# A change to a kernel

A Trainium2 kernel in raw Bass. Each change is traced through the code before it is run; then its result is given, and at the end why.

## The inputs

The reference program's inputs, by name, type and shape:

~~~text
x: float32 [4, 1024, 1024]
fside_BxSxS_0: float32 [4, 1024, 1024]
cond_512: float32 [4, 256]
L0_cond_w: float32 [1024]
L0_cond_u: float32 [1024]
L0_ffn_weight: float32 [1024, 1024]
L0_ffn_bias: float32 [1024]
~~~

## The kernel

This version passes the check below.

~~~python
from contextlib import ExitStack
import concourse.bass as bass
from concourse import mybir
from concourse.alu_op_type import AluOpType as ALU
P = 128
F32 = mybir.dt.float32
F16 = mybir.dt.float16
BF16 = mybir.dt.bfloat16
ACT = mybir.ActivationFunctionType
AX = mybir.AxisListType
E30 = 10686474581524.463
CAP = 30.0
DEN_MIN = 1e-8
LN_BIAS = 2.0 ** -60
S_MIN = 2.0 ** -40
HI_SCALE = 2.0 ** -4
LO_GAIN = 2.0 ** 14
SIGN = 0.5
TINY = 2.0 ** -126
TINY_GAIN = 2.0 ** 24
SEED = 2
def bi_wkv_binary_ffn(nc, x, k, cond, w, u, weight, bias, out):
    B, T, C = x.shape
    CT = C // P
    TT = T // P
    H = 512
    NH = T // H
    TH = H // P
    N = B * CT
    LAG = CT + 1
    TD = cond.shape[1]
    LAST = N - CT
    NO = 4
    SOON = N - 6
    NX = 3
    PLAIN = range(TT // 2 + 1, TT)
    assert T == C and NH == 2 and CT == 8 and N == 32
    MORE = {19: 23, 20: 25, 21: 28, 22: 30, 23: 32, 24: 32, 25: 36, 26: 39, 27: 42, 28: 45}
    def made(n):
        return 0 if n < LAG else 2 * LAST if n > N - 4 else MORE.get(n, 2 * (n - LAG + 1))
    CLEARED = {23: 32, 25: 35, 26: 38, 27: 41, 28: 44, 29: 47}
    def cleared(n):
        if n < LAG or n >= N - 2:
            return 0 if n < LAG else 2 * LAST
        return CLEARED.get(n, made(n) if made(n) == made(n - 1) else made(n) - 1)
    copied = {u - 1: n for n in range(N) for u in range(cleared(n - 1), cleared(n))}
    copied[2 * LAST - 1] = N - 2
    copied[4 * CT - 1] = LAST
    copied[4 * CT + 1] = LAST + 2
    added = []
    for m in range(LAST):
        n = copied[2 * m + 1] + 1
        while added.count(n) >= (2 if n >= N - 4 else 1) or added and n < added[-1]:
            n += 1
        added.append(n)
    assert added[-1] < N
    def summed(n):
        return [m for m in range(LAST) if added[m] == n]
    def tile_of(a, n):
        return a.rearrange("b (q p) (c f) -> b c p q f", p=P, f=P)[n // CT, n % CT]
    with ExitStack() as ctx:
        def sb(name, shape, dt=F32):
            return ctx.enter_context(nc.sbuf_tensor(name, shape, dt))
        def ps(name, shape, dt=F32):
            return ctx.enter_context(nc.psum_tensor(name, shape, dt))
        def sem(name):
            return ctx.enter_context(nc.semaphore(name))
        k_nat = [sb(f"k_nat{p}", [P, TT, P]) for p in range(2)]
        x_nat = [sb(f"x_nat{p}", [P, TT, P]) for p in range(NX)]
        pair = [sb(f"pair{p}", [P, 2, T]) for p in range(2)]
        ek = [a[:, 0, :] for a in pair]
        ekv = [a[:, 1, :] for a in pair]
        euk = [sb(f"euk{p}", [P, T]) for p in range(2)]
        own = [sb(f"own{p}", [P, T]) for p in range(2)]
        rec = [sb(f"rec{p}", [P, T]) for p in range(2)]
        wkv = [sb(f"wkv{p}", [P, T]) for p in range(2)]
        y_fm = [sb(f"y_fm{p}", [P, T]) for p in range(2)]
        o_nat = [sb(f"o_nat{p}", [P, TT, P]) for p in range(NO)]
        x_end = sb("x_end", [P, TT - 2, C])
        orow = sb("orow", [P, C])
        y_start = sb("y_start", [P, 2])
        acts = sb("acts", [P, 2, 2 * CT, T], F16)
        sgn = sb("sgn", [P, CT, C], F16)
        w_nat = y_fm
        junk = o_nat[2][:, :, :].rearrange("p q f -> p (q f)")
        park = [acts[:, 0, i, :].bitcast(F32) for i in range(CT)]
        s_nat = [o_nat[p][:, 0:TT // 2, :].rearrange("p q f -> p (q f)").bitcast(F16) for p in range(2)]
        ident = sb("ident", [P, P])
        ident16 = sb("ident16", [P, P], F16)
        rows = sb("rows", [3 * CT, P])
        wub = sb("wub", [P, 3 * CT])
        cond4 = sb("cond4", [B, TD])
        csum = sb("csum", [B, 1])
        ecs = sb("ecs", [P, B])
        tf1 = sb("tf1", [P, B])
        tf = sb("tf", [P, B])
        half = sb("half", [P, B])
        gain = sb("gain", [P, B])
        ew = sb("ew", [P, CT])
        eew = sb("eew", [P, CT])
        dec = sb("dec", [P, N])
        onem = sb("onem", [P, N])
        scl = sb("scl", [P, N])
        back = sb("back", [P, N])
        ucol = sb("ucol", [P, N])
        bcol = sb("bcol", [P, N])
        asum = sb("asum", [P, CT])
        oscale = sb("oscale", [P, N])
        lnb = sb("lnb", [P, 1])
        two = sb("two", [P, 1])
        tiny = sb("tiny", [P, 1])
        cap = sb("cap", [P, 1])
        lscl = sb("lscl", [P, N])
        iscl = sb("iscl", [P, N])
        capped = sb("capped", [P, N])
        kT = ps("kT", [P, T])
        sT = ps("sT", [P, T])
        prod = ps("prod", [P, NH, H])
        yT = ps("yT", [P, TH, P])
        cols = ps("cols", [P, H])
        cols_ps = cols[:, 0:2 * N].rearrange("p (a n) -> p a n", a=2)
        dec_ps, back_ps = cols_ps[:, 0, :], cols_ps[:, 1, :]
        wT = prod[:, 0, :].bitcast(F16).rearrange("p (c f) -> p c f", c=CT)
        wub_ps = yT[:, :, :].rearrange("p q f -> p (q f)")[:, 0:3 * CT]
        csum_ps = prod[:, 1, 0:B]
        s_par, s_cond, s_id, s_rows, s_wub, s_csum, s_every, s_ew, s_eew, s_ecs, s_const, s_ucol, s_dve, s_osc, s_gain = (
            sem(a) for a in ("s_par", "s_cond", "s_id", "s_rows", "s_wub", "s_csum", "s_every", "s_ew", "s_eew", "s_ecs",
                             "s_const", "s_ucol", "s_dve", "s_osc", "s_gain"))
        k_in, w_in, num_in = ([sem(f"{a}{p}") for p in range(2)] for a in ("k_in", "w_in", "num_in"))
        x_in = [sem(f"x_in{p}") for p in range(NX)]
        k_first = [sem(f"k_first{i}") for i in range(NH)]
        s_head, s_scl, s_lscl, s_capped = (sem(a) for a in ("s_head", "s_scl", "s_lscl", "s_capped"))
        o_out = [sem(f"o_out{p}") for p in range(NO)]
        x_out = [sem(f"x_out{b}") for b in range(B - 1)]
        t_in = {j: sem(f"t_in{j}") for j in PLAIN}
        t_out = [sem(f"t_out{q}") for q in range(TT)]
        b_in = [sem(f"b_in{q}") for q in range(TT)]
        s_tail, s_plain, s_soon = sem("s_tail"), sem("s_plain"), sem("s_soon")
        st = {a: sem("d_" + a) for a in (
            "kT", "below", "expE", "expU", "sig", "sT", "clamp", "val", "own", "Fd", "Fn", "starts", "yd", "yn", "den",
            "ln", "rec", "chk", "two", "inv", "gate", "base", "hi", "hib", "lo",
            "prod", "ev", "yT", "yc", "abs", "sgn", "wT", "wTc", "orow", "orow_sb", "early", "early_sb", "soon", "nat", "weighed", "joined", "scaled", "whole",
            "res", "prior_hi", "prior_hib", "prior_lo", "last_den", "last_ln", "last_rec", "last_chk", "last_inv", "last_gate",
            "last_base", "last_hi", "last_hib", "last_lo")}
        def seed(eng, *steps):
            for a in steps:
                eng.sem_inc(st[a], SEED)
        def done(eng, a, n):
            eng.wait_ge(st[a], n + 1 + SEED)
        def k_landed(eng, n):
            eng.wait_ge(k_in[n % 2], (n - 1 if n % 2 else n - 2) * 8 + 16)
        def landed(eng, sems, n, p):
            eng.wait_ge(sems[p], (n - p) * 8 + 16)
        def x_landed(eng, n):
            eng.wait_ge(x_in[n % NX], n // NX * 16 + 16)
        def flags(n):
            return dict(wt=int(n < CT), nxt=int(n + 1 < N), nxt3=int(n + 3 < N),
                        mid=int(1 <= n), low=int(2 <= n), late=int(LAG <= n))
        def run(step):
            for n in range(N):
                step(n, n % 2, **flags(n))
        yT_flat = yT[:, :, :].rearrange("p q f -> p (q f)")
        bank = [kT[:, 0:H], kT[:, H:T], prod[:, 0, :], yT_flat, prod[:, 1, :], cols[:, :], sT[:, H:T], sT[:, 0:H]]
        park_bank = [prod[:, 0, :], prod[:, 1, :], prod[:, 0, :], yT_flat, prod[:, 1, :], prod[:, 0, :], yT_flat,
                     prod[:, 1, :]]
        def made_in(u):
            return yT_flat if u == 4 * CT else prod[:, u % 2, :]
        def time_half(i):
            return slice(H, T) if i == 0 else slice(0, H)
        def x_of(n):
            return x_end[:, n - SOON, :].rearrange("p (q f) -> p q f", q=TT) if n >= SOON else x_nat[n % NX][:, :, :]
        def o_tail(j):
            if 3 <= j < TT - 2:
                return x_end[:, j - 3, :]
            if j == TT - 1:
                return x_end[:, 3, :]
            a = x_nat[(j + 2) % NX] if j < 3 else k_nat[0]
            return a[:, :, :].rearrange("p q f -> p (q f)")
        def rows_of(j):
            q = (j + TT // 2) % TT
            return slice(q * P, (q + 1) * P)
        def natural(a, j):
            return a[B - 1, rows_of(j), :]
        block = ctx.enter_context(nc.Block())
        @block.sync
        def _(sp):
            for i, a in enumerate((w, u, bias)):
                sp.dma_start(rows[i * CT:(i + 1) * CT, :], a.rearrange("(c p) -> c p", p=P)).then_inc(s_par, 16)
            sp.dma_start(cond4[:, :], cond).then_inc(s_cond, 16)
            sp.wait_ge(s_par, 48)
            sp.wait_ge(s_cond, 16)
            sp.dma_start(k_nat[1][:, :, :], tile_of(k, 1)).then_inc(k_in[1], 16)
            def load_x(n):
                sp.dma_start(x_nat[n % NX][:, :, :], tile_of(x, n)).then_inc(x_in[n % NX], 16)
            def load_tail(j):
                sp.wait_ge(b_in[j], 16)
                sp.dma_start(o_tail(j), natural(out, j)).then_inc(t_in[j], 16)
            def fill(b, q):
                t = slice(q * P, (q + 1) * P)
                sp.dma_start(out[b, t, :], x[b, t, :]).then_inc(x_out[b], 16)
            def fill_last(j):
                sp.dma_start(natural(out, j), natural(x, j)).then_inc(t_out[j], 16)
            load_x(0)
            load_x(1)
            def step(n, p, wt, nxt, nxt3, mid, low, late):
                if wt:
                    done(sp, "sgn", n - 2)
                    done(sp, "abs", n - 2)
                    sp.dma_start(w_nat[p][:, :], weight.rearrange("(o p) i -> o p i", p=P)[n])\
                      .then_inc(w_in[p], 16)
                if n == 0:
                    load_x(2)
                if nxt3:
                    done(sp, "kT", n + 1)
                    sp.dma_start(k_nat[1 - p][:, :, :], tile_of(k, n + 3)).then_inc(k_in[1 - p], 16)
                if mid and n + 2 < SOON:
                    done(sp, "sT", n - 1)
                    load_x(n + 2)
                if 4 <= n < 10:
                    sp.dma_start(x_of(SOON + n - 4), tile_of(x, SOON + n - 4)).then_inc(s_soon, 16)
                if n == N - 2:
                    done(sp, "sT", N - 4)
                    load_tail(5)
                    done(sp, "kT", N - 2)
                    load_tail(6)
                if n == N - 1:
                    done(sp, "sT", N - 3)
                    load_tail(7)
                if 1 <= n <= 3 * TT:
                    fill((n - 1) // TT, (n - 1) % TT)
                if 1 <= n <= TT:
                    fill_last(n - 1)
            run(step)
            for j in PLAIN:
                for h in range(NH):
                    done(sp, "res", 2 * j + h)
                    if j == TT - 1:
                        sp.dma_start(natural(out, j)[:, h * H:(h + 1) * H], o_tail(j)[:, h * H:(h + 1) * H])\
                          .then_inc(s_plain, 16)
                if j < TT - 1:
                    sp.dma_start(natural(out, j), o_tail(j)).then_inc(s_plain, 16)
            sp.wait_ge(s_plain, 16 * len(PLAIN) + 16)
            for p in range(NO):
                sp.wait_ge(o_out[p], 16 * len(range(p, LAST, NO)))
            sp.wait_ge(s_tail, 16 * (TT - len(PLAIN)))
        @block.gpsimd
        def _(pool):
            seed(pool, "chk", "inv", "base", "lo")
            pool.memset(ident[:, :], 1.0).then_inc(s_id, 1)
            pool.wait_ge(s_id, 1)
            pool.affine_select(out=ident[:, :], in_=ident[:, :], compare_op=ALU.is_equal, fill=0.0, base=0,
                               pattern=[[-1, P]], channel_multiplier=1).then_inc(s_id, 1)
            def low_half(n, p):
                done(pool, "hib", n)
                pool.tensor_tensor(acts[:, 1, n % (2 * CT), :], wkv[p][:, :], rec[p][:, :], ALU.subtract)\
                    .then_inc(st["lo"], 1)
            def biases(j):
                pool.wait_ge(t_out[j], 16)
                pool.dma_start(natural(out, j), bias.unsqueeze(0).to_broadcast([P, C]), accum_op=ALU.add)\
                    .then_inc(b_in[j], 16)
            def store(m):
                done(pool, "yc", 2 * m + 1)
                pool.wait_ge(x_out[m // CT], 16 * TT)
                pool.dma_start(tile_of(out, m), o_nat[m % NO][:, :, :], accum_op=ALU.add)\
                    .then_inc(o_out[m % NO], 16)
            def step(n, p, wt, nxt, nxt3, mid, low, late):
                W, R = wkv[1 - p][:, :], rec[1 - p][:, :]
                if mid:
                    done(pool, "yn", n - 1)
                    pool.dma_start(ekv[1 - p], own[1 - p][:, :], accum_op=ALU.add).then_inc(num_in[1 - p], 16)
                if 3 <= n < TT + 3:
                    biases(n - 3)
                ready = summed(n)
                if ready:
                    done(pool, "val", n)
                    store(ready[0])
                if mid:
                    done(pool, "rec", n - 1)
                    done(pool, "lo", n - 3)
                    pool.tensor_tensor(W, euk[1 - p][:, :], R, ALU.mult).then_inc(st["chk"], 1)
                for m in ready[1:]:
                    store(m)
                first = n % CT == 1 or n == N - 1
                if low and first:
                    low_half(n - 2, p)
                if mid:
                    done(pool, "two", n - 1)
                    pool.tensor_tensor(W, W, R, ALU.mult).then_inc(st["inv"], 1)
                if low and not first:
                    low_half(n - 2, p)
                if n == N - 1:
                    done(pool, "yn", n)
                    pool.dma_start(ekv[p], own[p][:, :], accum_op=ALU.add).then_inc(num_in[p], 16)
                if mid:
                    done(pool, "gate", n - 1)
                    landed(pool, num_in, n - 1, 1 - p)
                    pool.tensor_tensor(W, W, ekv[1 - p], ALU.mult).then_inc(st["base"], 1)
            run(step)
            def join(i):
                j, o = TT // 2 + i // 2, slice(i % 2 * H, (i % 2 + 1) * H)
                pool.tensor_tensor(park[i], park[i], orow[:, o], ALU.mult).then_inc(st["weighed"], 1)
                pool.wait_ge(st["weighed"], i - 1)
                pool.wait_ge(t_in[j], 16)
                pool.tensor_tensor(o_tail(j)[:, o], o_tail(j)[:, o], park[i], ALU.add).then_inc(st["joined"], 1)
            pool.wait_ge(st["last_base"], 2)
            pool.wait_ge(st["orow_sb"], 1)
            pool.wait_ge(st["early_sb"], CT)
            join(2)
            for j in range(TT - len(PLAIN)):
                join(3 + j)
                done(pool, "res", 2 * j + 1)
                pool.wait_ge(b_in[j], 16)
                pool.dma_start(natural(out, j), o_tail(j), accum_op=ALU.add).then_inc(s_tail, 16)
        @block.tensor
        def _(pe):
            seed(pe, "kT", "sT", "prod", "yT", "wT")
            def turn(dst, src, what, one):
                for q in range(src):
                    ins = pe.transpose(dst(q), what(q), one)
                return ins
            def k_turn(n, p):
                k_landed(pe, n)
                done(pe, "own", n - 1)
                turn(lambda q: kT[:, q * P:(q + 1) * P], TT, lambda q: k_nat[p][:, q, :],
                     ident[:, :]).then_inc(st["kT"], 1)
            def s_turn(n):
                if n < SOON:
                    done(pe, "sig", n)
                else:
                    pe.wait_ge(st["soon"], n - SOON + 1)
                done(pe, "gate", n - 1)
                turn(lambda q: sT[:, q * P:(q + 1) * P], TT, lambda q: x_of(n)[:, q, :],
                     ident[:, :]).then_inc(st["sT"], 1)
            def product(u, tiles):
                m, h = u // 2, u % 2
                for c in tiles:
                    for part, view in enumerate((sgn[:, :, :], sgn[:, :, :].bitcast(BF16))):
                        ins = pe.matmul(made_in(u), view[:, c, m % CT * P:m % CT * P + P],
                                        acts[:, part, m // CT % 2 * CT + c, h * H:(h + 1) * H],
                                        start=(part == 0 and c == 0), stop=(part == 1 and c == CT - 1))
                return ins
            def part(u, lo, hi):
                done(pe, "lo", u // (2 * CT) * CT + hi - 1)
                product(u, range(lo, hi))
            def rest(u):
                done(pe, "lo", u // (2 * CT) * CT + CT - 1)
                product(u, range(CT - 1, CT)).then_inc(st["prod"], 1)
            def unit(u):
                done(pe, "lo", u // (2 * CT) * CT + CT - 1)
                done(pe, "ev", u - 2)
                product(u, range(CT)).then_inc(st["prod"], 1)
            def turned(u):
                if 0 <= u < 2 * LAST:
                    done(pe, "ev", u)
                    done(pe, "yc", u - 1)
                    turn(lambda q: yT[:, q, :], TH,
                         lambda q: y_fm[u // 2 % 2][:, u % 2 * H + q * P:u % 2 * H + (q + 1) * P],
                         ident[:, :]).then_inc(st["yT"], 1)
            def begun(i):
                done(pe, "lo", N - 6)
                across(TT + i, park_bank[i], range(CT - 5), True, False)
                done(pe, "lo", N - 5)
                across(TT + i, park_bank[i], range(CT - 5, CT - 4), False, True).then_inc(st["early"], 1)
            def across(v, dst, tiles, begin, end):
                for c in tiles:
                    for part, view in enumerate((sgn[:, :, :], sgn[:, :, :].bitcast(BF16))):
                        ins = pe.matmul(dst, acts[:, part, LAST // CT % 2 * CT + c, rows_of(v // 2)],
                                        view[:, c, v % 2 * H:(v % 2 + 1) * H],
                                        start=(begin and part == 0 and c == tiles[0]),
                                        stop=(end and part == 1 and c == tiles[-1]))
                return ins
            pe.wait_ge(s_id, 2)
            pe.wait_ge(s_par, 48)
            pe.transpose(wub_ps, rows[:, :], ident[0:3 * CT, 0:3 * CT]).then_inc(s_rows, 1)
            pe.wait_ge(s_csum, 1)
            pe.matmul(csum_ps, csum[:, 0:1].to_broadcast([B, P]), ident[0:B, 0:B], start=True, stop=True)\
              .then_inc(s_every, 1)
            for i in range(NH):
                pe.wait_ge(k_first[i], 16)
                for q in range(i * TH, (i + 1) * TH):
                    ins = pe.transpose(kT[:, q * P:(q + 1) * P], k_nat[0][:, q, :], ident[:, :])
                ins.then_inc(s_head if i == 0 else st["kT"], 1)
            def step(n, p, wt, nxt, nxt3, mid, low, late):
                if n >= N - 2:
                    s_turn(n - 1)
                if n == N - 2:
                    done(pe, "ev", 2 * LAST - 2)
                    begun(0)
                    k_turn(n + 1, 1 - p)
                    turned(2 * LAST - 1)
                    begun(1)
                    pe.wait_ge(st["early_sb"], 1)
                    begun(2)
                    done(pe, "yc", 2 * LAST - 1)
                    begun(3)
                    pe.wait_ge(st["early_sb"], 2)
                    begun(4)
                    pe.wait_ge(st["early_sb"], 3)
                    begun(5)
                if n == N - 1:
                    pe.wait_ge(st["early_sb"], 4)
                    begun(6)
                    pe.wait_ge(st["early_sb"], 5)
                    begun(7)
                if n >= N - 2:
                    return
                units = list(range(made(n - 1), made(n)))
                sooner = N - 6 <= n
                if sooner:
                    s_turn(n - 1)
                first = n % CT == 1 and n >= LAG
                ahead = n == LAST
                split = units[0:3 if n == LAST + 1 else 2] if first else ()
                if first and n != LAST + 1:
                    done(pe, "ev", units[0] - 2)
                    part(units[0], 0, CT - 1)
                elif units and not first:
                    unit(units[0])
                if mid and not sooner:
                    s_turn(n - 1)
                if ahead:
                    turned(made(n) - 1)
                    for u in (made(n) + 1, made(n) + 2):
                        part(u, 0, CT - 2)
                if nxt:
                    k_turn(n + 1, 1 - p)
                if ahead:
                    done(pe, "yc", made(n) - 1)
                    part(made(n), 0, CT - 2)
                    for u in range(made(n), made(n) + 3):
                        part(u, CT - 2, CT - 1)
                if first and n != LAST + 1:
                    done(pe, "ev", units[1] - 2)
                    part(units[1], 0, CT - 1)
                if first:
                    rest(units[0])
                if n == LAST + 1:
                    rest(units[1])
                    rest(units[2])
                    turned(units[0])
                    unit(units[3])
                    turned(units[1])
                    units = ()
                if n == LAST + 2:
                    turned(units[0] - 2)
                for u in units[0:1]:
                    turned(u - 1)
                for u in units[1:]:
                    if u in split:
                        rest(u)
                    else:
                        unit(u)
                    turned(u - 1)
                if wt:
                    done(pe, "sgn", n)
                    done(pe, "wTc", n - 1)
                    turn(lambda c: wT[:, c, :], CT, lambda c: s_nat[p][:, c * P:(c + 1) * P],
                         ident16[:, :]).then_inc(st["wT"], 1)
                if not wt and not late:
                    done(pe, "wTc", CT - 1)
                    pe.wait_ge(s_osc, 1)
                    turn(lambda c: prod[:, c // TH, c % TH * P:(c % TH + 1) * P], CT,
                         lambda c: oscale[:, LAST + c:LAST + c + 1].to_broadcast([P, P]),
                         ident[:, :]).then_inc(st["orow"], 1)
                    pe.wait_ge(st["orow_sb"], 1)
            run(step)
            done(pe, "own", N - 1)
            done(pe, "lo", N - 4)
            for v in (0, 1):
                across(v, bank[v], range(CT - 3), True, False)
            pe.wait_ge(st["early_sb"], 6)
            across(2, bank[2], range(CT - 3), True, False)
            pe.wait_ge(st["early_sb"], 7)
            across(3, bank[3], range(CT - 3), True, False)
            s_turn(N - 1)
            pe.wait_ge(st["early_sb"], 8)
            across(4, bank[4], range(CT - 3), True, False)
            done(pe, "lo", N - 3)
            for v in range(5):
                across(v, bank[v], range(CT - 3, CT - 2), False, False)
            done(pe, "yd", N - 1)
            across(5, bank[5], range(CT - 2), True, False)
            pe.wait_ge(st["last_gate"], 1)
            across(6, bank[6], range(CT - 2), True, False)
            def ended(v, lo):
                across(v, bank[v % TT], range(lo, CT), v >= TT, True).then_inc(st["nat"], 1)
            pe.wait_ge(st["prior_lo"], 1)
            pe.wait_ge(st["last_lo"], 1)
            for v in range(5):
                ended(v, CT - 2)
            pe.wait_ge(st["last_gate"], 2)
            across(7, bank[7], range(CT - 2), True, False)
            for v in range(5, TT):
                ended(v, CT - 2)
            pe.wait_ge(st["prior_lo"], 2)
            pe.wait_ge(st["last_lo"], 2)
            for v in range(TT, 2 * TT):
                done(pe, "res", v - TT)
                ended(v, CT - 4)
        @block.scalar
        def _(act):
            seed(act, "below", "expE", "expU", "sig", "ln", "rec", "two", "hi", "hib", "ev", "yc", "abs", "sgn", "wTc")
            for i in range(NH):
                act.dma_start(k_nat[0][:, i * TH:(i + 1) * TH, :], tile_of(k, 0)[:, i * TH:(i + 1) * TH, :])\
                   .then_inc(k_first[i], 16)
            act.preload_act_table_set("natural_log_exp_and_others")
            act.wait_ge(s_wub, 1)
            act.activation(ew[:, :], wub[:, 0:CT], ACT.Exp).then_inc(s_ew, 1)
            act.wait_ge(s_ew, 1)
            act.activation(eew[:, :], ew[:, :], ACT.Exp, scale=-1.0).then_inc(s_eew, 1)
            act.wait_ge(s_every, 1)
            act.activation(ecs[:, :], csum_ps, ACT.Exp, scale=-1.0).then_inc(s_ecs, 1)
            def exps(n, p):
                done(act, "kT", n)
                done(act, "den", n - 2)
                act.activation(ek[p], kT[:, :], ACT.Relu, scale=-1.0, bias=cap[:, 0:1]).then_inc(st["below"], 1)
                act.wait_ge(s_capped, 1)
                done(act, "below", n - 1)
                act.activation(ek[p], ek[p], ACT.Exp, scale=-1.0, bias=capped[:, n:n + 1]).then_inc(st["expE"], 1)
                act.activation(euk[p][:, :], kT[:, :], ACT.Exp, bias=ucol[:, n:n + 1])\
                   .then_inc(st["expU"], 1)
            def evac(u):
                m, h = u // 2, u % 2
                act.wait_ge(s_osc, 1)
                done(act, "prod", u)
                if u >= 4:
                    done(act, "yT", u - 4)
                act.activation(y_fm[m % 2][:, h * H:(h + 1) * H], made_in(u), ACT.Identity,
                               scale=oscale[:, m:m + 1], bias=bcol[:, m:m + 1]).then_inc(st["ev"], 1)
            def y_copy(u):
                m, h = u // 2, u % 2
                if h == 0 and m >= NO:
                    act.wait_ge(o_out[m % NO], m // NO * 16)
                done(act, "yT", u)
                act.copy(o_nat[m % NO][:, h * TH:(h + 1) * TH, :], yT[:, :, :]).then_inc(st["yc"], 1)
            def clear(lo, hi):
                for u in range(lo, hi):
                    evac(u)
                    if u >= 1:
                        y_copy(u - 1)
            def inverse(n, p):
                done(act, "den", n)
                done(act, "lo", n - 2)
                act.activation(rec[p][:, :], euk[p][:, :], ACT.Ln, bias=lnb[:, 0:1]).then_inc(st["ln"], 1)
                done(act, "ln", n)
                act.activation(rec[p][:, :], rec[p][:, :], ACT.Exp, scale=-1.0).then_inc(st["rec"], 1)
            def halves(n, p):
                if n >= 2 * CT:
                    done(act, "prod", n // CT * 2 * CT - 2 * CT - 1)
                high = acts[:, 0, n % (2 * CT), :]
                act.mul(high, wkv[p][:, :], 1.0 / LO_GAIN).then_inc(st["hi"], 1)
                done(act, "hi", n)
                act.mul(rec[p][:, :], high, LO_GAIN).then_inc(st["hib"], 1)
            def early_out(i):
                act.wait_ge(st["early"], i + 1)
                act.copy(park[i], park_bank[i]).then_inc(st["early_sb"], 1)
            act.wait_ge(s_const, 5)
            act.wait_ge(s_ucol, 2)
            act.wait_ge(s_head, 1)
            act.activation(ek[0][:, 0:H], kT[:, 0:H], ACT.Exp)
            done(act, "kT", 0)
            act.activation(ek[0][:, H:T], kT[:, H:T], ACT.Exp).then_inc(st["expE"], 1)
            act.activation(euk[0][:, :], kT[:, :], ACT.Exp, bias=ucol[:, 0:1]).then_inc(st["expU"], 1)
            act.dma_start(k_nat[0][:, :, :], tile_of(k, 2)).then_inc(k_in[0], 16)
            act.wait_ge(s_scl, 1)
            act.activation(lscl[:, :], scl[:, :], ACT.Ln).then_inc(s_lscl, 1)
            act.wait_ge(s_lscl, 1)
            act.activation(iscl[:, :], lscl[:, :], ACT.Exp, scale=-1.0).then_inc(s_lscl, 1)
            def step(n, p, wt, nxt, nxt3, mid, low, late):
                if mid:
                    inverse(n - 1, 1 - p)
                if n == LAST + 2:
                    y_copy(4 * CT + 1)
                if n == N - 2:
                    clear(cleared(n - 1), cleared(n))
                if n == N - 1:
                    early_out(4)
                    early_out(5)
                if low:
                    done(act, "base", n - 2)
                    halves(n - 2, p)
                sooner = cleared(n - 1) if n == LAST + 2 else min(made(n - 1), cleared(n - 1) + 1)
                if not wt and not late:
                    done(act, "abs", CT - 1)
                    act.wait_ge(s_gain, 1)
                    for b in range(B):
                        ins = act.activation(oscale[:, b * CT:(b + 1) * CT], asum[:, :], ACT.Identity,
                                             scale=gain[:, b:b + 1])
                    ins.then_inc(s_osc, 1)
                if n == LAST:
                    y_copy(4 * CT - 1)
                if late and n < N - 2:
                    clear(cleared(n - 1), sooner)
                if mid:
                    done(act, "chk", n - 1)
                    act.activation(wkv[1 - p][:, :], wkv[1 - p][:, :], ACT.Identity,
                                   scale=-HI_SCALE * LO_GAIN, bias=two[:, 0:1]).then_inc(st["two"], 1)
                if n == N - 2:
                    early_out(0)
                    y_copy(2 * LAST - 1)
                if n == N - 1:
                    early_out(6)
                    early_out(7)
                if LAST + 1 < n < N - 2:
                    clear(sooner, min(sooner + 1, cleared(n)))
                    sooner += 1
                if nxt:
                    exps(n + 1, 1 - p)
                if n == N - 2:
                    for i in (1, 2, 3):
                        early_out(i)
                if late:
                    later = max(sooner, min(cleared(n), made(n - 1) + 1))
                    if n == LAST + 1:
                        evac(4 * CT)
                        evac(4 * CT + 1)
                        y_copy(4 * CT)
                        evac(4 * CT + 2)
                    elif n < N - 2:
                        clear(sooner, later)
                if wt:
                    landed(act, w_in, n, p)
                    done(act, "abs", n - 1)
                    act.activation(junk, w_nat[p][:, :], ACT.Abs, accum_out=asum[:, n:n + 1])\
                       .then_inc(st["abs"], 1)
                    done(act, "wT", n - 2)
                    act.activation(s_nat[p], w_nat[p][:, :], ACT.Sign, scale=TINY_GAIN, bias=tiny[:, 0:1])\
                       .then_inc(st["sgn"], 1)
                if p == 0 and n < SOON:
                    for i in range(2):
                        x_landed(act, n + i)
                        act.activation(x_of(n + i), x_of(n + i), ACT.Sigmoid).then_inc(st["sig"], 1)
                    act.preload_act_table_set("natural_log_exp_and_others")
                if n in (11, 13, 15):
                    for i in range(n - 11, n - 9):
                        act.wait_ge(s_soon, 16 * (N - SOON))
                        act.activation(x_of(SOON + i), x_of(SOON + i), ACT.Sigmoid).then_inc(st["soon"], 1)
                    act.preload_act_table_set("natural_log_exp_and_others")
                if wt:
                    done(act, "wT", n)
                    act.mul(sgn[:, :, n * P:(n + 1) * P], wT, SIGN).then_inc(st["wTc"], 1)
                if not wt and not late:
                    act.wait_ge(st["orow"], 1)
                    act.copy(orow[:, 0:H], prod[:, 0, :])
                    act.copy(orow[:, H:C], prod[:, 1, :]).then_inc(st["orow_sb"], 1)
                if late and n < N - 2 and n != LAST + 1:
                    clear(later, cleared(n))
            run(step)
            def last_inverse(i):
                t = time_half(i)
                act.wait_ge(st["last_den"], i + 1)
                act.activation(rec[1][:, t], euk[1][:, t], ACT.Ln, bias=lnb[:, 0:1]).then_inc(st["last_ln"], 1)
                act.wait_ge(st["last_ln"], i + 1)
                act.activation(rec[1][:, t], rec[1][:, t], ACT.Exp, scale=-1.0).then_inc(st["last_rec"], 1)
            def last_halves(i):
                t = time_half(i)
                high = acts[:, 0, (N - 1) % (2 * CT), t]
                act.wait_ge(st["last_base"], i + 1)
                act.mul(high, wkv[1][:, t], 1.0 / LO_GAIN).then_inc(st["last_hi"], 1)
                act.wait_ge(st["last_hi"], i + 1)
                act.mul(rec[1][:, t], high, LO_GAIN).then_inc(st["last_hib"], 1)
            def prior_halves(i):
                t = time_half(i)
                high = acts[:, 0, (N - 2) % (2 * CT), t]
                done(act, "base", N - 2)
                act.mul(high, wkv[0][:, t], 1.0 / LO_GAIN).then_inc(st["prior_hi"], 1)
                act.wait_ge(st["prior_hi"], i + 1)
                act.mul(rec[0][:, t], high, LO_GAIN).then_inc(st["prior_hib"], 1)
            done(act, "lo", N - 3)
            last_inverse(0)
            prior_halves(0)
            last_inverse(1)
            last_halves(0)
            prior_halves(1)
            last_halves(1)
        @block.vector
        def _(dve):
            seed(dve, "clamp", "val", "own", "Fd", "Fn", "starts", "yd", "yn", "den", "gate", "res")
            c = [0]
            def link(ins):
                c[0] += 1
                ins.then_inc(s_dve, 1)
                dve.wait_ge(s_dve, c[0])
            def per_batch(col):
                return col.unsqueeze(1).to_broadcast([P, B, CT])
            dve.wait_ge(s_id, 2)
            dve.tensor_copy(ident16[:, :], ident[:, :]).then_inc(s_const, 1)
            dve.memset(lnb[:, :], LN_BIAS).then_inc(s_const, 1)
            dve.memset(two[:, :], 2.0 * HI_SCALE * LO_GAIN).then_inc(s_const, 1)
            dve.memset(tiny[:, :], TINY).then_inc(s_const, 1)
            dve.memset(cap[:, :], CAP).then_inc(s_const, 1)
            dve.wait_ge(s_cond, 16)
            dve.tensor_reduce(csum[:, :], cond4[:, :], AX.X, ALU.add).then_inc(s_csum, 1)
            dve.wait_ge(s_rows, 1)
            dve.tensor_copy(wub[:, :], wub_ps).then_inc(s_wub, 1)
            dve.wait_ge(s_wub, 1)
            dve.tensor_copy(ucol[:, :].rearrange("p (b c) -> p b c", b=B), per_batch(wub[:, CT:2 * CT]))\
               .then_inc(s_ucol, 1)
            dve.tensor_copy(bcol[:, :].rearrange("p (b c) -> p b c", b=B), per_batch(wub[:, 2 * CT:3 * CT]))\
               .then_inc(s_ucol, 1)
            dve.wait_ge(s_ecs, 1)
            link(dve.tensor_scalar(tf1[:, :], ecs[:, :], 1.0, None, ALU.add))
            link(dve.reciprocal(tf[:, :], tf1[:, :]))
            link(dve.tensor_scalar(half[:, :], tf[:, :], 0.5, 0.5, ALU.mult, ALU.add))
            dve.wait_ge(s_eew, 1)
            link(dve.tensor_tensor(dec[:, :].rearrange("p (b c) -> p b c", b=B), per_batch(eew[:, :]),
                                   half[:, :].unsqueeze(2).to_broadcast([P, B, CT]), ALU.mult))
            link(dve.tensor_scalar(onem[:, :], dec[:, :], -1.0, 1.0, ALU.mult, ALU.add))
            link(dve.scalar_tensor_tensor(scl[:, :], dec[:, :], 1.0, onem[:, :], ALU.add, ALU.mult))
            dve.tensor_scalar(scl[:, :], scl[:, :], S_MIN, None, ALU.max).then_inc(s_scl, 1)
            dve.wait_ge(s_scl, 1)
            link(dve.tensor_copy(dec_ps, dec[:, :]))
            link(dve.reciprocal(back[:, :], scl[:, :]))
            def shares():
                link(dve.tensor_tensor(back_ps, back[:, :], dec[:, :], ALU.mult))
                dve.tensor_scalar(gain[:, :], tf[:, :], 0.2 / HI_SCALE / (C * SIGN), 0.8 / HI_SCALE / (C * SIGN),
                                  ALU.mult, ALU.add).then_inc(s_gain, 1)
            def caps():
                dve.wait_ge(s_lscl, 2)
                link(dve.tensor_tensor(iscl[:, :], iscl[:, :], scl[:, :], ALU.mult))
                dve.scalar_tensor_tensor(capped[:, :], iscl[:, :], CAP - 1.0, lscl[:, :], ALU.add, ALU.add)\
                   .then_inc(s_capped, 1)
            def forward(buf, n, kind):
                d = dec_ps[:, n:n + 1].to_broadcast([P, T])
                dve.tensor_tensor_scan(buf, d, buf, 0.0, ALU.mult, ALU.add).then_inc(st["F" + kind], 1)
            def starts(n, p):
                done(dve, "Fd", n)
                done(dve, "Fn", n)
                dve.tensor_tensor(y_start[:, :].unsqueeze(2), pair[p][:, :, T - 1:T],
                                  back_ps[:, n:n + 1].unsqueeze(1).to_broadcast([P, 2, 1]), ALU.mult)\
                   .then_inc(st["starts"], 1)
            def backward(buf, n, kind):
                d = dec_ps[:, n:n + 1].to_broadcast([P, T])
                i = 0 if kind == "d" else 1
                done(dve, "starts", n)
                dve.tensor_tensor_scan(buf[:, ::-1], d, buf[:, ::-1], y_start[:, i:i + 1], ALU.mult, ALU.add)\
                   .then_inc(st["y" + kind], 1)
            def step(n, p, wt, nxt, nxt3, mid, low, late):
                m = n - LAG
                E, V, U, W = ek[p], ekv[p], euk[p][:, :], wkv[1 - p][:, :]
                done(dve, "expE", n)
                if n == 0:
                    dve.tensor_scalar(E, E, E30, scl[:, 0:1], ALU.min, ALU.mult).then_inc(st["clamp"], 1)
                    shares()
                    done(dve, "clamp", 0)
                done(dve, "base", n - 2)
                done(dve, "expU", n)
                dve.tensor_tensor(V, E, kT[:, :], ALU.mult).then_inc(st["val"], 1)
                dve.scalar_tensor_tensor(own[p][:, :], U, E30, kT[:, :], ALU.min, ALU.mult)\
                   .then_inc(st["own"], 1)
                if n == 0:
                    caps()
                forward(E, n, "d")
                done(dve, "val", n)
                forward(V, n, "n")
                starts(n, p)
                backward(V, n, "n")
                if mid:
                    done(dve, "inv", n - 1)
                    done(dve, "sT", n - 1)
                    dve.scalar_tensor_tensor(W, W, HI_SCALE * LO_GAIN / DEN_MIN, sT[:, :], ALU.min, ALU.mult)\
                       .then_inc(st["gate"], 1)
                backward(E, n, "d")
                done(dve, "yd", n)
                if n < N - 1:
                    dve.scalar_tensor_tensor(U, U, E30, E, ALU.min, ALU.add).then_inc(st["den"], 1)
            run(step)
            S = HI_SCALE * LO_GAIN
            def last_den(i):
                t = time_half(i)
                dve.scalar_tensor_tensor(euk[1][:, t], euk[1][:, t], E30, ek[1][:, t], ALU.min, ALU.add)\
                   .then_inc(st["last_den"], 1)
            def last_refine(i):
                t = time_half(i)
                W, R = wkv[1][:, t], rec[1][:, t]
                dve.wait_ge(st["last_rec"], i + 1)
                dve.scalar_tensor_tensor(W, euk[1][:, t], -S, R, ALU.mult, ALU.mult).then_inc(st["last_chk"], 1)
                dve.wait_ge(st["last_chk"], i + 1)
                dve.scalar_tensor_tensor(W, W, 2.0 * S, R, ALU.add, ALU.mult).then_inc(st["last_inv"], 1)
            def last_gate(i):
                t = time_half(i)
                W = wkv[1][:, t]
                dve.wait_ge(st["last_inv"], i + 1)
                done(dve, "sT", N - 1)
                dve.scalar_tensor_tensor(W, W, S / DEN_MIN, sT[:, t], ALU.min, ALU.mult).then_inc(st["last_gate"], 1)
                dve.wait_ge(st["last_gate"], i + 1)
                landed(dve, num_in, N - 1, 1)
                dve.tensor_tensor(W, W, ekv[1][:, t], ALU.mult).then_inc(st["last_base"], 1)
            def prior_lo(i):
                t = time_half(i)
                dve.wait_ge(st["prior_hib"], i + 1)
                dve.tensor_tensor(acts[:, 1, (N - 2) % (2 * CT), t], wkv[0][:, t], rec[0][:, t], ALU.subtract)\
                   .then_inc(st["prior_lo"], 1)
            def last_lo(i):
                t = time_half(i)
                dve.wait_ge(st["last_hib"], i + 1)
                dve.tensor_tensor(acts[:, 1, (N - 1) % (2 * CT), t], wkv[1][:, t], rec[1][:, t], ALU.subtract)\
                   .then_inc(st["last_lo"], 1)
            last_den(0)
            last_den(1)
            last_refine(0)
            last_gate(0)
            prior_lo(0)
            last_refine(1)
            last_lo(0)
            last_gate(1)
            for v in range(2 * TT):
                o = slice(v % 2 * H, (v % 2 + 1) * H)
                dve.wait_ge(st["nat"], v + 1)
                dve.wait_ge(st["orow_sb"], 1)
                if v // 2 in PLAIN:
                    dve.tensor_tensor(bank[v % TT], bank[v % TT], orow[:, o], ALU.mult).then_inc(st["scaled"], 1)
                    dve.wait_ge(st["scaled"], v - 2 * PLAIN[0] + 1)
                    dve.wait_ge(st["joined"], v - 2 * PLAIN[0] + 1)
                    dve.tensor_tensor(o_tail(v // 2)[:, o], bank[v % TT], o_tail(v // 2)[:, o], ALU.add)\
                       .then_inc(st["res"], 1)
                    continue
                if v >= TT:
                    dve.wait_ge(st["early_sb"], CT)
                    dve.tensor_tensor(bank[v % TT], bank[v % TT], park[v - TT], ALU.add).then_inc(st["whole"], 1)
                    dve.wait_ge(st["whole"], v - TT + 1)
                dve.tensor_tensor(o_tail(v // 2)[:, o], bank[v % TT], orow[:, o], ALU.mult).then_inc(st["res"], 1)
                if v == 0:
                    prior_lo(1)
                    last_lo(1)
_INS = ["x", "fside_BxSxS_0", "cond_512", "L0_cond_w", "L0_cond_u", "L0_ffn_weight", "L0_ffn_bias"]
_OUTS = [((4, 1024, 1024), "float32")]
def kernel(**inputs):
    import numpy as _np
    import concourse.bacc as _bacc
    from concourse import mybir as _mybir
    from concourse.bass_utils import run_bass_kernel_spmd as _run
    nc = _bacc.Bacc("TRN2", target_bir_lowering=False, num_devices=1)
    arrays, args = {}, []
    for name in _INS:
        a = _np.ascontiguousarray(inputs[name])
        arrays[f"in_{name}_dram"] = a
        args.append(nc.dram_tensor(f"in_{name}_dram", a.shape, _mybir.dt.from_np(a.dtype), kind="ExternalInput").ap())
    for i, (shape, dtype) in enumerate(_OUTS):
        dt = _mybir.dt.from_np(_np.dtype(dtype))
        args.append(nc.dram_tensor(f"out_{i}_dram", shape, dt, kind="ExternalOutput").ap())
    bi_wkv_binary_ffn(nc, *args)
    r = _run(nc, [arrays], core_ids=[0])
    return r.results[0]["out_0_dram"]
~~~

## The check

Each version is built for the chip and then run in the instruction-level simulator with its race detector on. The run must end, and the outputs must be finite and agree with the reference within bounds. A version can fail by a data race, a semaphore race, a deadlock, NaN or inf, wrong values, a read of memory that it has not written, or a refusal by the build. The simulator fills memory that was never written with NaN and refuses most reads of bytes that still belong to an earlier tile.

## Change 1, to the kernel above

~~~diff
--- before.py
+++ after.py
@@ -33,6 +33,7 @@
     NO = 4
     SOON = N - 6
     NX = 3
+    NV = 3
     PLAIN = range(TT // 2 + 1, TT)
     assert T == C and NH == 2 and CT == 8 and N == 32
     MORE = {19: 23, 20: 25, 21: 28, 22: 30, 23: 32, 24: 32, 25: 36, 26: 39, 27: 42, 28: 45}
@@ -67,9 +68,9 @@
             return ctx.enter_context(nc.semaphore(name))
         k_nat = [sb(f"k_nat{p}", [P, TT, P]) for p in range(2)]
         x_nat = [sb(f"x_nat{p}", [P, TT, P]) for p in range(NX)]
-        pair = [sb(f"pair{p}", [P, 2, T]) for p in range(2)]
-        ek = [a[:, 0, :] for a in pair]
-        ekv = [a[:, 1, :] for a in pair]
+        terms = sb("terms", [P, 2 + NV, T])
+        ek = [terms[:, p, :] for p in range(2)]
+        ekv = [terms[:, 2 + p, :] for p in range(NV)]
         euk = [sb(f"euk{p}", [P, T]) for p in range(2)]
         own = [sb(f"own{p}", [P, T]) for p in range(2)]
         rec = [sb(f"rec{p}", [P, T]) for p in range(2)]
@@ -87,9 +88,9 @@
         s_nat = [o_nat[p][:, 0:TT // 2, :].rearrange("p q f -> p (q f)").bitcast(F16) for p in range(2)]
         ident = sb("ident", [P, P])
         ident16 = sb("ident16", [P, P], F16)
-        rows = sb("rows", [3 * CT, P])
+        rows = x_end[0:3 * CT, 0, 0:P]
         wub = sb("wub", [P, 3 * CT])
-        cond4 = sb("cond4", [B, TD])
+        cond4 = x_end[0:B, 1, 0:TD]
         csum = sb("csum", [B, 1])
         ecs = sb("ecs", [P, B])
         tf1 = sb("tf1", [P, B])
@@ -185,8 +186,8 @@
         @block.sync
         def _(sp):
             for i, a in enumerate((w, u, bias)):
-                sp.dma_start(rows[i * CT:(i + 1) * CT, :], a.rearrange("(c p) -> c p", p=P)).then_inc(s_par, 16)
-            sp.dma_start(cond4[:, :], cond).then_inc(s_cond, 16)
+                sp.dma_start(x_end[i * CT:(i + 1) * CT, 0, 0:P], a.rearrange("(c p) -> c p", p=P)).then_inc(s_par, 16)
+            sp.dma_start(cond4, cond).then_inc(s_cond, 16)
             sp.wait_ge(s_par, 48)
             sp.wait_ge(s_cond, 16)
             sp.dma_start(k_nat[1][:, :, :], tile_of(k, 1)).then_inc(k_in[1], 16)
@@ -263,38 +264,31 @@
                 pool.wait_ge(x_out[m // CT], 16 * TT)
                 pool.dma_start(tile_of(out, m), o_nat[m % NO][:, :, :], accum_op=ALU.add)\
                     .then_inc(o_out[m % NO], 16)
+            def base(n):
+                done(pool, "gate", n)
+                landed(pool, num_in, n, n % 2)
+                pool.tensor_tensor(wkv[n % 2][:, :], wkv[n % 2][:, :], ekv[n % NV], ALU.mult).then_inc(st["base"], 1)
             def step(n, p, wt, nxt, nxt3, mid, low, late):
                 W, R = wkv[1 - p][:, :], rec[1 - p][:, :]
-                if mid:
-                    done(pool, "yn", n - 1)
-                    pool.dma_start(ekv[1 - p], own[1 - p][:, :], accum_op=ALU.add).then_inc(num_in[1 - p], 16)
+                if low:
+                    base(n - 2)
                 if 3 <= n < TT + 3:
                     biases(n - 3)
-                ready = summed(n)
-                if ready:
-                    done(pool, "val", n)
-                    store(ready[0])
                 if mid:
                     done(pool, "rec", n - 1)
                     done(pool, "lo", n - 3)
                     pool.tensor_tensor(W, euk[1 - p][:, :], R, ALU.mult).then_inc(st["chk"], 1)
-                for m in ready[1:]:
-                    store(m)
-                first = n % CT == 1 or n == N - 1
-                if low and first:
+                if low:
                     low_half(n - 2, p)
                 if mid:
                     done(pool, "two", n - 1)
                     pool.tensor_tensor(W, W, R, ALU.mult).then_inc(st["inv"], 1)
-                if low and not first:
-                    low_half(n - 2, p)
+                done(pool, "yn", n)
+                pool.dma_start(ekv[n % NV], own[p][:, :], accum_op=ALU.add).then_inc(num_in[p], 16)
                 if n == N - 1:
-                    done(pool, "yn", n)
-                    pool.dma_start(ekv[p], own[p][:, :], accum_op=ALU.add).then_inc(num_in[p], 16)
-                if mid:
-                    done(pool, "gate", n - 1)
-                    landed(pool, num_in, n - 1, 1 - p)
-                    pool.tensor_tensor(W, W, ekv[1 - p], ALU.mult).then_inc(st["base"], 1)
+                    base(n - 1)
+                for m in summed(n):
+                    store(m)
             run(step)
             def join(i):
                 j, o = TT // 2 + i // 2, slice(i % 2 * H, (i % 2 + 1) * H)
@@ -371,7 +365,7 @@
                 return ins
             pe.wait_ge(s_id, 2)
             pe.wait_ge(s_par, 48)
-            pe.transpose(wub_ps, rows[:, :], ident[0:3 * CT, 0:3 * CT]).then_inc(s_rows, 1)
+            pe.transpose(wub_ps, rows, ident[0:3 * CT, 0:3 * CT]).then_inc(s_rows, 1)
             pe.wait_ge(s_csum, 1)
             pe.matmul(csum_ps, csum[:, 0:1].to_broadcast([B, P]), ident[0:B, 0:B], start=True, stop=True)\
               .then_inc(s_every, 1)
@@ -576,9 +570,6 @@
                 if n == N - 1:
                     early_out(4)
                     early_out(5)
-                if low:
-                    done(act, "base", n - 2)
-                    halves(n - 2, p)
                 sooner = cleared(n - 1) if n == LAST + 2 else min(made(n - 1), cleared(n - 1) + 1)
                 if not wt and not late:
                     done(act, "abs", CT - 1)
@@ -591,6 +582,9 @@
                     y_copy(4 * CT - 1)
                 if late and n < N - 2:
                     clear(cleared(n - 1), sooner)
+                if low:
+                    done(act, "base", n - 2)
+                    halves(n - 2, p)
                 if mid:
                     done(act, "chk", n - 1)
                     act.activation(wkv[1 - p][:, :], wkv[1 - p][:, :], ACT.Identity,
@@ -690,7 +684,7 @@
             dve.memset(tiny[:, :], TINY).then_inc(s_const, 1)
             dve.memset(cap[:, :], CAP).then_inc(s_const, 1)
             dve.wait_ge(s_cond, 16)
-            dve.tensor_reduce(csum[:, :], cond4[:, :], AX.X, ALU.add).then_inc(s_csum, 1)
+            dve.tensor_reduce(csum[:, :], cond4, AX.X, ALU.add).then_inc(s_csum, 1)
             dve.wait_ge(s_rows, 1)
             dve.tensor_copy(wub[:, :], wub_ps).then_inc(s_wub, 1)
             dve.wait_ge(s_wub, 1)
@@ -726,7 +720,7 @@
             def starts(n, p):
                 done(dve, "Fd", n)
                 done(dve, "Fn", n)
-                dve.tensor_tensor(y_start[:, :].unsqueeze(2), pair[p][:, :, T - 1:T],
+                dve.tensor_tensor(y_start[:, :].unsqueeze(2), terms[:, p:3 + n % NV:2 + n % NV - p, T - 1:T],
                                   back_ps[:, n:n + 1].unsqueeze(1).to_broadcast([P, 2, 1]), ALU.mult)\
                    .then_inc(st["starts"], 1)
             def backward(buf, n, kind):
@@ -737,15 +731,17 @@
                    .then_inc(st["y" + kind], 1)
             def step(n, p, wt, nxt, nxt3, mid, low, late):
                 m = n - LAG
-                E, V, U, W = ek[p], ekv[p], euk[p][:, :], wkv[1 - p][:, :]
+                E, V, U, W = ek[p], ekv[n % NV], euk[p][:, :], wkv[1 - p][:, :]
                 done(dve, "expE", n)
                 if n == 0:
                     dve.tensor_scalar(E, E, E30, scl[:, 0:1], ALU.min, ALU.mult).then_inc(st["clamp"], 1)
                     shares()
                     done(dve, "clamp", 0)
-                done(dve, "base", n - 2)
+                done(dve, "base", n - NV)
                 done(dve, "expU", n)
                 dve.tensor_tensor(V, E, kT[:, :], ALU.mult).then_inc(st["val"], 1)
+                if low:
+                    landed(dve, num_in, n - 2, p)
                 dve.scalar_tensor_tensor(own[p][:, :], U, E30, kT[:, :], ALU.min, ALU.mult)\
                    .then_inc(st["own"], 1)
                 if n == 0:
@@ -754,16 +750,20 @@
                 done(dve, "val", n)
                 forward(V, n, "n")
                 starts(n, p)
-                backward(V, n, "n")
-                if mid:
+                def gate():
                     done(dve, "inv", n - 1)
                     done(dve, "sT", n - 1)
                     dve.scalar_tensor_tensor(W, W, HI_SCALE * LO_GAIN / DEN_MIN, sT[:, :], ALU.min, ALU.mult)\
                        .then_inc(st["gate"], 1)
+                backward(V, n, "n")
+                if n == N - 1:
+                    gate()
                 backward(E, n, "d")
                 done(dve, "yd", n)
                 if n < N - 1:
                     dve.scalar_tensor_tensor(U, U, E30, E, ALU.min, ALU.add).then_inc(st["den"], 1)
+                    if mid:
+                        gate()
             run(step)
             S = HI_SCALE * LO_GAIN
             def last_den(i):
@@ -785,7 +785,7 @@
                 dve.scalar_tensor_tensor(W, W, S / DEN_MIN, sT[:, t], ALU.min, ALU.mult).then_inc(st["last_gate"], 1)
                 dve.wait_ge(st["last_gate"], i + 1)
                 landed(dve, num_in, N - 1, 1)
-                dve.tensor_tensor(W, W, ekv[1][:, t], ALU.mult).then_inc(st["last_base"], 1)
+                dve.tensor_tensor(W, W, ekv[(N - 1) % NV][:, t], ALU.mult).then_inc(st["last_base"], 1)
             def prior_lo(i):
                 t = time_half(i)
                 dve.wait_ge(st["prior_hib"], i + 1)
~~~

### Trace

1. The hunks, in the diff's order.
 - `NV = 3` is new. `pair` (2 x 8192 B) becomes `terms` `[P, 5, T]`; `ek` is slots 0-1, `ekv` slots 2-4.
 - `rows` and `cond4` become views of `x_end` slots 0 and 1; their loads on sync follow.
 - Pool: `base` moves from the end of step n-> start of step n+1 (as `base(n - 2)`); the `num_in` DMA moves to the end of its own step; all stores move to the step's end; `low_half` always precedes `inv`.
 - PE and DVE operand spellings: `rows`, `cond4`.
 - Scalar: `halves` moves behind the first `clear` and `y_copy(4 * CT - 1)`.
 - DVE: `starts` uses a stepped slice of `terms`; V is `ekv[n % NV]`; the waits become `base` n-3 plus `landed(num_in, n-2)`; `gate` goes after `den`, except in step 31.

2. Space, bytes per partition.
 - k_nat 8192, x_nat 12288, terms 20480; euk, own, rec, wkv, y_fm 40960; o_nat 16384, x_end 24576, orow 4096, acts 65536, sgn 16384: 208896.
 - Small tensors: 8+512+256+96+4+80+64+768+32+128+16+384 = 2348. Total 211244.
 - The Trainium skill's SBUF page leaves about 208 KiB (212992) after the descriptor scratch. Rounding the small ones to 32 B adds about 250, so 211.5 KB still fits.

3. Aliased `x_end`. Is slot 0 or 1 overwritten before its early reader finishes?
 - PE reads `rows` after `s_par` 48, which covers all 24 partitions. DVE reads `cond4` after `s_cond` 16. TD elements fit in the C-wide slot.
 - The overwrites are sync's loads at steps 4 and 5, after `done(sp, "kT", n + 1)` (tile 5 at step 4). PE transposes `rows` before any k turn, and waits `s_csum`, DVE's read, before its first. Matmuls complete in program order. Closed by that `kT` wait.

4. `terms[:, p:3 + n % NV:2 + n % NV - p, T-1:T]`.
 - v=0,p=0: 0:3:2 gives 0,2. v=0,p=1: 1:3:1 gives 1,2. v=2,p=0: 0:5:4 gives 0,4. v=2,p=1: 1:5:3 gives 1,4.
 - Always two entries, `ek[p]` then `ekv[v]`, matching `y_start` columns d and n. The step lies in the free dimension, which is legal.

5. `ekv` lifetime. Tile n writes slot n%3 after `done(dve, "base", n - NV)`. The last reader of tile n-3 is `base(n-3)`, which itself waited for the accumulating DMA to land. At n=0 the wait target is -3+1+2 = 0; at n=3 it needs base(0), issued in Pool step 2. The last tile reads `ekv[31 % 3]`, slot 1 of three, the same one its DMA filled.

6. `own[p]` used to be protected by `base` n-2. The replacement is `landed(dve, num_in, n - 2, p)`: n=2 gives 16, n=3 gives 16, n=31 gives 240. DMA n follows `yn` n, which follows this wait, so two DMAs never share one semaphore in flight. Pool's `base(n-2)` also waits before issuing DMA n. The final DVE wait is 256 = 16 DMAs x 16. No mixed increments result.

7. `wkv` and `rec`. `chk(n-1)` writes `wkv[1-p]` after `done(pool, "lo", n - 3)`; `lo` implies `hib`, hence `hi`. `base(n-2)` works in `wkv[p]` after `gate`. `inverse(n-1)` waits `lo` n-3 before rewriting `rec[1-p]`. `halves(n-2)` rewrites `rec[p]` after `base(n-2)`, hence after `inv`. `exps(n+1)` overwrites `euk[1-p]` only after scalar waited `chk` n-1. These all close.

8. Does the moved work form a cycle? First trips: Pool step 0 waits `yn` 0 and issues the DMA; step 1 does chk(0), inv(0), DMA 1; DVE step 1 does den(1), then gate(0); Pool step 2 does base(0).
 - Middle: Pool step n needs gate(n-2) from DVE step n-1, rec(n-1) after den(n-1), hib(n-2) and two(n-1) from scalar step n. DVE step n reaches `yn` n needing only base(n-3), num_in(n-2), kT(n) and exps from scalar step n-1. gate(n-1) then needs inv(n-1), which Pool issues before it waits for `yn` n. `s_turn(n-1)` needs gate(n-2), an earlier DVE step.
 - Last: DVE step 31 issues `yn`, then gate(30); Pool has issued inv(30) before waiting `yn` 31, then `base(30)`. No cycle.

9. Scalar's `clear` now precedes `halves(n-2)`. Do its units need lo(n-2)? The units are below `made(n-1)`, from PE step n-1, which needs at most lo(n-3): step 9 needs lo 7, Pool step 9, and step 10 clears unit 1. At n=24 `y_copy(31)` precedes halves(22): PE calls `turned(31)` before `part(...)` waits for lo 21, and its `s_turn(23)` needs gate(22) of DVE step 23. It cannot block.

10. Later stores: can a `y_copy` wait for a store that is behind scalar? `added` by hand: m0..m11 at 11..22, m12..m16 at 23..27, m17,m18 at 28, m19,m20 at 29, m21,m22 at 30, m23 at 31.
 - The tight case is tile 21: `y_copy(42)` in scalar step 28 waits `o_out[1]` >= 80, which needs store(17), now at the end of Pool step 28.
 - In step 28 cleared runs 41 to 44: clear(41,42) before `halves`, clear(42,43) after `two`, and clear(43,44), with `y_copy(42)`, at the very end. Pool's hib(26), two(27) and yn(28) do not need that tail. It resolves.
 - Tile 22 (step 29) needs store 18 of step 28; tile 23 (step 30) needs store 19 of step 29. Both are earlier steps. store(17)'s `yc` 35 dates from step 26.

11. Tail. `begun` needs lo 26 and 27, Pool steps 28 and 29. `early_out(4)` at step 31 needs PE step 30, whose `k_turn(31)` needs own(30). `done(act, "lo", N - 3)` is lo 29 in Pool step 31, before `yn` 31. `prior_halves` waits base 30. PE's use of `cols` still waits `yd` 31, and its use of `sT` waits `last_gate`.

12. Engine rules. `base` on Pool has SBUF operands only. `gate` has one PSUM tensor. All two-input SBUF operands start at partition 0. The arithmetic is unchanged; the order of the factors is the same.

13. Weighing. No fault was found. The riskiest new access is DVE's rewrite of `own[p]` beside the accumulating DMA, closed by `landed(dve, num_in, n - 2, p)`; next is the late store 17, closed by `y_copy(42)` sitting at the end of step 28. The residual doubt is how exactly the race detector treats the stepped slice across `terms` and the narrow space margin. The version is expected to pass.

Verdict before the run: it passes the check (chance of passing: 87 in 100).

### Result

The version passed the check. It also gave the right result on a Trainium2 chip.

## Why change 1 passed

A near version failed with a data race:

~~~text
RaceCondition: Single-core race (core 0)
WRITE(own0) without proper synchronization with prior op READ(own0) that updates num_in0 to 16, but this WRITE only waited on num_in0 >= 0. The prior op is SDMA packets on SWDGE queue 0 (qPoolDynamic) engines 0,1,2,3,4,5,6,7,8,9,10,11,12,13,14,15 (#0 on engine 0).
Prior Instruction I-263 :  PL DMACopy wait:S[d_yn]>=3 out=[dt.float32@terms_set+2048:[[5120, 128], [1, 1024]]] in=[dt.float32@own0_set:[[1024, 128], [1, 1024]]] queue=qPoolDynamic mode=Copy oob_is_err=True cce_op=AluOpType.add single_packet=False ant_dge_precooked=False  update:S[num_in0]+=16
[cut]
~~~

From that version to this one:

~~~diff
--- before.py
+++ after.py
@@ -741,4 +741,6 @@
                 done(dve, "expU", n)
                 dve.tensor_tensor(V, E, kT[:, :], ALU.mult).then_inc(st["val"], 1)
+                if low:
+                    landed(dve, num_in, n - 2, p)
                 dve.scalar_tensor_tensor(own[p][:, :], U, E30, kT[:, :], ALU.min, ALU.mult)\
                    .then_inc(st["own"], 1)
~~~

The rule comes from the code: a buffer that a DMA reads may be rewritten by a compute instruction only once that DMA is known to have finished, here by its semaphore count. The Trainium skill's DMA page says the full increment is what shows that the transfer has finished.

The easiest break is `own[p]`. Pool's accumulating DMA for tile n-2 reads `own[p][:, :]`, and DVE step n rewrites it. In the kernel before the change, `done(dve, "base", n - 2)` protected it, because that `base` came after `landed(pool, num_in, n - 1, 1 - p)` one step earlier. The change weakens the wait to `done(dve, "base", n - NV)`, tile n-3, which implies nothing about DMA n-2. `landed(dve, num_in, n - 2, p)` restores the order: 16 at n=2, 240 at n=31.

The near version lacks just that line and its `if low:`. Its message names READ(own0) by I-263, with `d_yn` >= 3 and destination `terms_set+2048`. That is tile 0's DMA into slot 2, `ekv[0]`. The racing WRITE(own0) "only waited on num_in0 >= 0". Its instruction is cut off, but it is likely the `own` write of DVE step 2, where the target for `base` is -1+1+2 = 2, the seed.

The trace in hindsight. The forecast was right. Step 6 decided it: it named the protection lost with `base` n-2 and the `landed` line that replaces it, and the near version's race confirms that reading. The recounted figures hold: 211244 bytes, slot pairs such as 1:5:3 giving 1 and 4, waits of 16, 240 and 256, the store schedule with m17 and m18 at step 28, and `o_out[1]` at 80 for tile 21. The pass settles both doubts of step 13 for the build and the simulator: the stepped slice across `terms` and the space margin. The reported chip run gave the right result too. No step rested on a left-out line.

To carry over. When a ring is deepened and a wait is relaxed from tile n-2 to n-3, list every buffer that the old wait also guarded. A source of an in-flight DMA that is still double-buffered needs its own wait on that DMA's semaphore, unless another wait or drain still covers it.
